# A change to a kernel

A Trainium2 kernel in raw Bass. Each change is traced through the code before it is run; then its result is given, and at the end why.

## The inputs

From the reference program:

~~~python
kernel_name = 'mk_cond_resid_d2_seqx_r2_4a87ed'
_drawn_inputs = setup_inputs
def setup_inputs(seed: int=0):
    np.random.seed(seed)
    _w = jnp.asarray
    def _rec_inputs():
        import jax
        import jax.numpy as jnp
        _rk = jax.random.key(seed)
        x = -0.000125 + 0.9999 * jax.random.normal(jax.random.fold_in(_rk, 1), (4, 1024, 512), jnp.float32)
        _lenS = 1024 - jax.random.randint(jax.random.fold_in(_rk, 7), (4,), 0, max(1, 1024 // 4) + 1, jnp.int32)
        _lenS2 = 1024 - jax.random.randint(jax.random.fold_in(_rk, 8), (4,), 0, max(1, 1024 // 4) + 1, jnp.int32)
        cond_1024 = 0.00513981 + 1.0024 * jax.random.normal(jax.random.fold_in(_rk, 11), (4, 512), jnp.float32)
        return (x, cond_1024)
    x, cond_1024 = _rec_inputs()
    def _L0_cond_setup():
        import jax, jax.numpy as jnp
        import numpy as np
        IN_FEATURES = 512
        OUT_FEATURES = 512
        BATCH = 32
        SEQ = 512
        EPS = 1e-08
        key = jax.random.key(seed)
        k1, k2, k3 = jax.random.split(key, 3)
        Efou = jax.random.normal(k1, (BATCH, SEQ, IN_FEATURES), dtype=jnp.float32)
        y = jax.random.normal(k2, (BATCH, IN_FEATURES), dtype=jnp.float32)
        weight = jax.random.normal(k3, (IN_FEATURES, OUT_FEATURES), dtype=jnp.float32)
        return {'Efou': Efou, 'y': y, 'weight': weight}
    _L0_cond_all = _L0_cond_setup()
    _L0_cond_in = {k: v for k, v in _L0_cond_all.items() if k in ('weight',)}
    del _L0_cond_all
    def _L1_cond_setup():
        import jax, jax.numpy as jnp
        import numpy as np
        D, HS, HE, E, K = (512, 1024, 512, 8, 2)
        B, T = (4, 512)
        N_SHARED = 1
        key = jax.random.key(seed)
        ks = jax.random.split(key, 9)
        g = lambda k, shape, s: jax.random.normal(k, shape, jnp.float32) * s
        return {'x': g(ks[0], (B, T, D), 1.0), 't_emb': g(ks[1], (B, D), 1.0), 'router_W': g(ks[2], (2 * D, E), 0.01), 'router_bias': jnp.zeros((E,), jnp.float32), 'w1': g(ks[3], (D, HS), 0.02), 'w3': g(ks[4], (D, HS), 0.02), 'w2': g(ks[5], (HS, D), 0.02), 'W1e': g(ks[6], (E, D, HE), 0.02), 'W2e': g(ks[7], (E, HE, D), 0.02)}
    _L1_cond_all = _L1_cond_setup()
    _L1_cond_in = {k: v for k, v in _L1_cond_all.items() if k in ('router_W', 'router_bias', 'w1', 'w3', 'w2', 'W1e', 'W2e')}
    del _L1_cond_all
    return {'x': x, 'cond_1024': cond_1024, 'L0_cond_weight': _L0_cond_in['weight'], 'L1_cond_router_W': _L1_cond_in['router_W'], 'L1_cond_router_bias': _L1_cond_in['router_bias'], 'L1_cond_w1': _L1_cond_in['w1'], 'L1_cond_w3': _L1_cond_in['w3'], 'L1_cond_w2': _L1_cond_in['w2'], 'L1_cond_W1e': _L1_cond_in['W1e'], 'L1_cond_W2e': _L1_cond_in['W2e']}
def setup_inputs(seed=0):
    import zlib
    import numpy as np
    out = dict(_drawn_inputs(seed))
    spreads = {'L1_cond_router_bias': (0.0, 0.769)}
    factors = {'L1_cond_router_W': 19.985}
    for name, (base, spread) in spreads.items():
        noise = np.random.default_rng([zlib.crc32(name.encode()), seed]).standard_normal(out[name].shape)
        drawn = base * np.exp(spread * noise) if base else spread * noise
        out[name] = jnp.asarray(drawn.astype(out[name].dtype))
    for name, factor in factors.items():
        out[name] = (out[name] * factor).astype(out[name].dtype)
    return out
~~~

## The kernel

This version passes the check below. Parts that the changes do not touch are left out, as marked.

~~~python
import numpy as np
import concourse.bass as bass
from concourse import mybir
from concourse.alu_op_type import AluOpType as ALU
from contextlib import ExitStack
FP32 = mybir.dt.float32
FP32R = mybir.dt.float32r
INT32 = mybir.dt.int32
ACT = mybir.ActivationFunctionType
AX = mybir.AxisListType
P = 128
BATCH, SEQ, D = 4, 1024, 512
TOK = BATCH * SEQ
DC = D // P
HS = 1024
HC = HS // P
HE = 512
E = 8
K = 2
BLK = 512
NBLK = TOK // BLK
SUB = BLK // P
NT = TOK // P
RING = 4
TILES = K * TOK // P + E - 1
PAIR = 2
PADDED = -(-TILES // PAIR) * PAIR
SLOTS = PADDED * P
TURNS = TILES // RING
PADROWS = P
Q = 32
PADS = (SLOTS - K * TOK) // P
ROW = D + 2
XB = 4
EPS = 1e-8
THIRD = 1.0 / 3.0
PIECE = 1024
HALF = DC * D
EP = E * 2 * HALF // PIECE
WRING = 4
HRING = 2 * WRING
KIB = 1024
C_ID, C_TRI, C_ONE, C_THR, C_REV, C_TIX, C_END = 0, 128, 256, 384, 416, 424, 424 + TILES
def piece_at(n, hc):
    if isinstance(n, int) and n < 2:
        half, m = HC // 2 * n, hc
    elif hc % 2 == 0:
        half, m = HC // 4 * (n + 2), hc // 2
    else:
        return None
    return half * 2 + m, half + m // 2, half + (m + 1) // 2, m % 2
def shared_moe_kernel(nc, xT, w0, condT, router_w, router_b, shared_w, expert_w, consts, tokid, padslots, padrows, out):
    ctx = ExitStack()
    with ctx:
        base = -(-nc.sbuf_base // 128) * 128
        def sb(name, shape, dt, kib):
            return nc.alloc_sbuf_tensor_at(name, [P] + shape, dt, offset=base + int(kib * KIB))
        def sem(name):
            return ctx.enter_context(nc.semaphore(name))
        x1t = sb("x1t", [2, DC, BLK], FP32, 0)
        w13h = sb("w13h", [HC, 2, DC, P], FP32R, 16)
        w13l = sb("w13l", [HC, 2, DC, P], FP32R, 48)
        wmh = sb("wmh", [2, DC, D], FP32R, 80)
        wml = sb("wml", [2, DC, D], FP32R, 96)
        w2h = wmh[:, :, :, :].rearrange("p b c n -> p (b c) n")
        w2l = wml[:, :, :, :].rearrange("p b c n -> p (b c) n")
        xin = sb("xin", [2, DC, BLK], FP32, 144)
# ... lines 68 to 70 left out
        xh = sb("xh", [2, DC, BLK], FP32R, 128)
        xl = sb("xl", [2, DC, BLK], FP32R, 112)
# ... lines 73 to 83 left out
        w0sq = sb("w0sq", [DC, D], FP32, 160)
# ... lines 85 to 90 left out
        w0s = sb("w0s", [DC, D], FP32, 184)
# ... lines 92 to 96 left out
        def small(name, shape, dt=FP32):
            n = 1
            for s in shape:
                n *= s
            t = sb(name, shape, dt, at[0])
            at[0] += -(-n * 4 // 32) * 32 / KIB
            assert base + at[0] * KIB <= nc.sbuf_usable_end
            return t
# ... lines 105 to 110 left out
        mod = small("mod", [DC, BATCH])
        modsq = small("modsq", [DC, BATCH])
        dvar = small("dvar", [DC, BATCH])
        dtmp = small("dtmp", [DC, BATCH])
        dsc = small("dsc", [DC, BATCH])
        rconst = small("rconst", [BATCH, E])
        score = small("score", [NT, E])
# ... lines 118 to 128 left out
        s32 = small("s32", [8, NT])
        pairs = [ctx.enter_context(nc.psum_tensor(f"banks{2 * i}", [P, 2, 512], FP32)) for i in range(4)]
        bank = [pairs[i // 2][:, i % 2, :] for i in range(8)]
        lin_ps, log_ps, misc_ps = bank[0:2], pairs[2], bank[6]
        a_ps, b_ps, o_ps = bank[0:2], bank[2:4], bank[4:8]
        rank_ps = bank[0]
        ht_ps, h_ps, y_ps = bank[0:2], bank[2:4], bank[6:8]
        x1t_d = nc.dram_tensor("x1t_d", [NBLK, P, DC, BLK], FP32)
        x1_d = nc.dram_tensor("x1_d", [TOK, D], FP32)
        xs_d = nc.dram_tensor("xs_d", [SLOTS, ROW], FP32)
        we_d = nc.dram_tensor("we_d", [EP, P, 2, PIECE], FP32R)
        xs_rec = xs_d[0:SLOTS, D:ROW].rearrange("(t p) c -> p t c", p=P).bitcast(INT32)
        small_in = sem("small_in")
        cond_in = sem("cond_in")
        w0_in = [sem(f"w0_in{k}") for k in range(2)]
        pads_in = sem("pads_in")
        xin_in = [sem(f"xin_in{j}") for j in range(2)]
        wraw_in = [sem(f"wraw_in{j}") for j in range(2)]
        xh_ready, xl_ready = sem("xh_ready"), sem("xl_ready")
        wmh_ready, wml_ready = sem("wmh_ready"), sem("wml_ready")
        prep = sem("prep")
        misc_done = sem("misc_done")
        root = sem("root")
        lin_done = sem("lin_done")
        x1t_done = sem("x1t_done")
# ... lines 154 to 157 left out
        w_high, w_split = sem("w_high"), sem("w_split")
        logit_done, score_done = sem("logit_done"), sem("score_done")
# ... lines 160 to 184 left out
        def _(sp):
            for j in range(2):
                sp.sem_inc(x1t_out[j], 16)
                sp.sem_inc(ehl_out[j], 16)
            sp.dma_start(cnd[:, :, :], condT).then_inc(cond_in, 16)
            for k in range(2):
                sp.dma_start(w0s[:, :, k * D // 2:(k + 1) * D // 2], w0[:, :, k * D // 2:(k + 1) * D // 2]).then_inc(w0_in[k], 16)
            sp.dma_start(rw[:, :, :], router_w).then_inc(small_in, 16)
            sp.dma_start(xin[:, 0], xT[0]).then_inc(xin_in[0], 16)
            sp.dma_start(cst[:, :], consts).then_inc(small_in, 16)
            sp.dma_start(rb[:, :], router_b).then_inc(small_in, 16)
            sp.dma_start(tid[:, :], tokid).then_inc(small_in, 16)
            sp.dma_start(xin[:, 1], xT[1]).then_inc(xin_in[1], 16)
            for j in range(2):
                sp.dma_start(wraw[:, j, :], shared_w[j]).then_inc(wraw_in[j], 16)
            sp.dma_start(out[TOK:TOK + PADROWS, :], padrows).then_inc(pads_in, 16)
            for n in range(NBLK):
                j = n % 2
                sp.wait_ge(xh_ready, 4 * n + 4)
                sp.wait_ge(x1t_done, 4 * n + 4 + 2)
                if n < NBLK - 2:
                    sp.dma_start(xin[:, j], xT[n + 2]).then_inc(xin_in[j], 16)
                else:
                    sp.wait_ge(x1t_out[j], 16 + 16)
                    sp.dma_start(xin[:, j], x1t_d[j]).then_inc(xin_in[j], 16)
                sp.dma_start(x1t_d[n], x1t[:, j]).then_inc(x1t_out[j], 16)
                sp.wait_ge(w_split, n + 1)
                sp.dma_start(wraw[:, j, :], shared_w[n + 2]).then_inc(wraw_in[j], 16)
# ... lines 213 to 219 left out
            def load_res(n):
                sp.wait_ge(o_done, 4 * n)
                sp.wait_ge(x1_out, 16 * (P // Q) * (n + 1))
                sp.dma_start(xres[:, :, :], x1_d[bass.ds(n * BLK, BLK), :].rearrange("(s p) d -> p s d", p=P)).then_inc(xres_in, 16)
            def store_out(n):
                sp.wait_ge(o_done, 4 * n + 4)
                sp.dma_start(out[bass.ds(n * BLK, BLK), :].rearrange("(s p) d -> p s d", p=P), outst[:, :, :]).then_inc(out_stored, 16)
            def store_x1(n):
                sp.wait_ge(x1_turned, DC * (n + 1))
                for g in range(P // Q):
                    sp.dma_start(x1_d[n * BLK:(n + 1) * BLK, g * P:(g + 1) * P].rearrange("(a t) d -> t a d", t=Q),
                                 x1tok[g * Q:(g + 1) * Q].rearrange("p a c n -> p a (c n)")).then_inc(x1_out, 16)
            def load_x1t(n, j):
                sp.wait_ge(xh_ready, 4 * (NBLK + n + 1))
                sp.wait_ge(xl_ready, 4 * (NBLK + n + 1))
                sp.wait_ge(x1_turned, DC * (n + 1))
                sp.dma_start(xin[:, j], x1t_d[bass.ds(n + 2, 1)].rearrange("a p c t -> p (a c) t")).then_inc(xin_in[j], 16)
            def move_piece(n, hc):
                q, _, half, j = piece_at(n, hc)
                if q + 1 < EP:
                    sp.wait_ge(ehl_out[1 - j], 16 * half + 16)
                    sp.dma_start(eraw[:, 1 - j, 1], expert_w[q + 1]).then_inc(er_in[1 - j], 16)
                sp.wait_ge(el_ready, q + 1)
                sp.dma_start(we_d[q].rearrange("p s n -> p (s n)").bitcast(FP32), ehl[:, j].bitcast(FP32)).then_inc(ehl_out[j], 16)
            for n in range(NBLK - 2):
                for hc in range(HC):
                    if piece_at(n, hc):
                        move_piece(n, hc)
                    if n == 0 and hc == 0:
                        store_x1(0)
                    if hc == 1:
                        if n:
                            store_out(n - 1)
                        load_res(n)
                    if hc == 5:
                        store_x1(n + 1)
                        load_x1t(n, n % 2)
            def table(row_, r, most):
                return sp.value_load(loads[0:1, row_, r:r + 1], min_val=0, max_val=most)
            def load_weight(i, e, place):
                sp.dma_start(we[:, place, i % 2].rearrange("p a h s c n -> p (a h) (s c n)").bitcast(FP32),
                             we_d[bass.ds(e * 4 + i % 2 * 2, 2)].rearrange("h p s n -> p h (s n)").bitcast(FP32)).then_inc(we_in[i % HRING], 16)
            def load_in_parts(i, e, place):
                for q in range(4):
                    sp.dma_start(we[:, bass.ds(place, 1), i % 2, q // 2, q % 2].rearrange("p a c n -> p (a c n)").bitcast(FP32),
                                 we_d[bass.ds(e * 4 + i % 2 * 2 + q // 2, 1), :, q % 2].rearrange("a p n -> p (a n)").bitcast(FP32)).then_inc(we_in[i % HRING], 16)
                    sp.wait_ge(we_in[i % HRING], 16 + 16 * (q + 1))
                sp.sem_inc(weights_in, 1)
            def weight_loaded(i):
                sp.wait_ge(we_in[i % HRING], 16 * (i // HRING) + 16)
                sp.sem_inc(weights_in, 1)
# ... lines 271 to 308 left out
        def _(pe):
            pe.sem_inc(lin_done, 1)
            pe.sem_inc(mm2_done, 1)
            for o in range(DC):
                if o % 2 == 0:
                    pe.wait_ge(prep, 3 + o // 2)
                for c in range(DC):
                    last = pe.matmul(misc_ps[:, o * BATCH:(o + 1) * BATCH], w0sq[:, c, o * P:(o + 1) * P], modsq[:, c, :],
                                     start=(c == 0), stop=(c == DC - 1))
            last.then_inc(misc_done, 1)
            def condition_logits():
                pe.wait_ge(prep, 5)
                pe.wait_ge(small_in, 64)
                for c in range(DC):
                    last = pe.matmul(misc_ps[:, 16:16 + BATCH * E], ones, condp[:, c].rearrange("p b e -> p (b e)"),
                                     start=(c == 0), stop=(c == DC - 1))
                last.then_inc(misc_done, 1)
            def linear(n, wb, j):
                for o in range(DC):
                    pe.wait_ge(x1t_done, 4 * n + o + 1)
                    for c in range(DC):
                        if o == 0:
                            pe.wait_ge(xl_ready, 4 * n + c + 1)
                        w_hi, w_lo = wmh[:, wb, c, o * P:(o + 1) * P], wml[:, wb, c, o * P:(o + 1) * P]
                        pe.matmul(lin_ps[o % 2][:, :], w_hi, xh[:, j, c, :], start=(c == 0), stop=False)
                        pe.matmul(lin_ps[o % 2][:, :], w_hi, xl[:, j, c, :], start=False, stop=False)
                        last = pe.matmul(lin_ps[o % 2][:, :], w_lo, xh[:, j, c, :], start=False, stop=(c == DC - 1))
                    last.then_inc(lin_done, 1)
            def logits(n, j):
                for o in range(DC):
                    pe.wait_ge(x1t_done, 4 * n + o + 1 + 2)
                    for s in range(SUB):
                        last = pe.matmul(log_ps[s * Q:(s + 1) * Q, n // 4, n % 4 * P:(n % 4 + 1) * P], rwide[:, o * E:o * E + Q],
                                         x1t[:, j, o, s * P:(s + 1) * P], start=(o == 0), stop=(o == DC - 1))
                last.then_inc(log_done, 1)
            for n in range(NBLK):
                if n % 2 == 0:
                    pe.wait_ge(wml_ready, DC * (n // 2 + 1))
                linear(n, n // 2 % 2, n % 2)
                if n:
                    logits(n - 1, (n - 1) % 2)
                else:
                    condition_logits()
            logits(NBLK - 1, 1)
            def up(n, hc, j):
                q = HC * n + hc
                if hc == 0:
                    pe.wait_ge(xl_ready, 4 * (NBLK + n + 1))
                pe.wait_ge(gm_done, q + 1)
                for ps, m in ((a_ps, 0), (b_ps, 1)):
                    for c in range(DC):
                        w_hi, w_lo = w13h[:, hc, m, c, :], w13l[:, hc, m, c, :]
                        pe.matmul(ps[hc % 2][:, :], w_hi, xh[:, j, c, :], start=(c == 0), stop=False)
                        pe.matmul(ps[hc % 2][:, :], w_hi, xl[:, j, c, :], start=False, stop=False)
                        last = pe.matmul(ps[hc % 2][:, :], w_lo, xh[:, j, c, :], start=False, stop=(c == DC - 1))
                last.then_inc(ab_done, 1)
            def down(n, hc):
                q = HC * n + hc
                pe.wait_ge(gl_ready, q + 1)
                if hc == 0:
                    pe.wait_ge(o_done, 4 * n)
                k = hc % 2
                for s in range(SUB):
                    g_hi, g_lo = gh[:, k, s * P:(s + 1) * P], gl[:, k, s * P:(s + 1) * P]
                    pe.matmul(o_ps[s][:, :], g_hi, w2h[:, hc, :], start=(hc == 0), stop=False)
                    pe.matmul(o_ps[s][:, :], g_hi, w2l[:, hc, :], start=False, stop=False)
                    last = pe.matmul(o_ps[s][:, :], g_lo, w2h[:, hc, :], start=False, stop=(hc == HC - 1))
                last.then_inc(down_done, 1)
            def shared_block(n, j):
                for hc in range(HC):
                    up(n, hc, j)
                    if hc:
                        down(n, hc - 1)
                    else:
                        down(n - 1, HC - 1)
            pe.wait_ge(w_split, HC)
            pe.wait_ge(x1t_done, DC * NBLK + 2)
            up(0, 0, 0)
            pe.wait_ge(logit_done, 1)
            for hc in range(1, HC):
                up(0, hc, 0)
                pe.wait_ge(w_split, HC + 1 + (hc - 1) // 2)
                down(0, hc - 1)
            for hc in range(HC):
                if hc == 5:
# ... lines 394 to 407 left out
            def transpose_h(t, k):
                pe.wait_ge(hid_done, t + 1 + 2)
                pe.wait_ge(hidt_done, t + 1)
                for c in range(DC):
                    last = pe.transpose(ht_ps[k % 2][:, c * P:(c + 1) * P], hid[:, k % 2, c * P:(c + 1) * P], ident)
                last.then_inc(th_done, 1)
            def product(ps, high, low, place, m):
                for c in range(DC):
                    w_hi, w_lo = (we[:, bass.ds(place, 1), m, c // 2, part, c % 2, :].rearrange("p a n -> p (a n)") for part in range(2))
                    pe.matmul(ps, high[:, c, :], w_hi, start=(c == 0), stop=False)
                    pe.matmul(ps, high[:, c, :], w_lo, start=False, stop=False)
                    last = pe.matmul(ps, low[:, c, :], w_hi, start=False, stop=(c == DC - 1))
                return last
            def expert_of(t):
                return (pe.value_load(turn_of[0:1, bass.ds(t, 1)], min_val=0, max_val=E - 1),
                        pe.value_load(place_of[0:1, bass.ds(t, 1)], min_val=0, max_val=WRING - 1))
            def matmul1(t, k):
                turn, place = expert_of(t)
                pe.wait_ge(weights_in, 2 * turn + 1)
                pe.wait_ge(xgt_done, t + 1 + 2)
                pe.wait_ge(hid_done, t + 1)
                product(h_ps[k % 2][:, :], xgth[:, k % 2], xgtl[:, k % 2], place, 0).then_inc(mm1_done, 1)
            def matmul2(t, k):
                turn, place = expert_of(t)
                pe.wait_ge(weights_in, 2 * turn + 2)
                pe.wait_ge(hidt_done, t + 1 + 2)
                pe.wait_ge(ys_done, t + 1)
                product(y_ps[k % 2][:, :], hidth[:, k % 2], hidtl[:, k % 2], place, 1).then_inc(mm2_done, 1)
# ... lines 436 to 453 left out
        @block.scalar
        def _(act):
            act.sem_inc(hid_done, 2)
            def x_high(j, c):
                act.activation(xh[:, j, c, :], xin[:, j, c, :], ACT.Copy).then_inc(xh_ready, 1)
            def weight_high(b):
                if b > 1:
                    act.wait_ge(lin_done, 2 * DC * (b - 1) + 1)
                for c in range(DC):
                    act.activation(wmh[:, b % 2, c, :], w0s[:, c, :], ACT.Copy,
                                   scale=mod[:, c, b:b + 1]).then_inc(wmh_ready, 1)
            for k in range(2):
                act.wait_ge(w0_in[k], 16)
            act.wait_ge(prep, 1)
            weight_high(0)
            act.wait_ge(xin_in[0], 16)
            for c in range(DC):
                x_high(0, c)
            act.wait_ge(prep, 6)
            act.activation(dtmp[:, :, :], dvar[:, :, :], ACT.Sqrt).then_inc(root, 1)
            for n in range(NBLK):
                act.wait_ge(xin_in[(n + 1) % 2], 16 * ((n + 1) // 2) + 16)
                act.wait_ge(lin_done, DC * n + 1)
                for c in range(DC):
                    x_high((n + 1) % 2, c)
                if n % 2 == 0 and n + 2 < NBLK:
                    weight_high(n // 2 + 1)
                act.wait_ge(wraw_in[n % 2], 16 * (n // 2) + 16)
                act.activation(w13h[:, n].rearrange("p m c n -> p (m c n)"), wraw[:, n % 2, :], ACT.Copy).then_inc(w_high, 1)
            def w2_high(g):
                act.wait_ge(wraw_in[g % 2], 16 * ((HC + g) // 2) + 16)
                act.wait_ge(lin_done, DC * NBLK + 1)
                act.activation(w2h[:, 2 * g:2 * g + 2, :].rearrange("p b n -> p (b n)"), wraw[:, g % 2, :],
                               ACT.Copy).then_inc(w_high, 1)
            w2_high(0)
            act.wait_ge(logit_done, 1)
            act.activation(score[:, :, :], score[:, :, :], ACT.Sigmoid).then_inc(score_done, 1)
            def gate(n, hc):
                act.wait_ge(ab_done, HC * n + hc + 1)
                act.activation(sil[:, hc % 2, :], a_ps[hc % 2][:, :], ACT.Silu).then_inc(sil_done, 1)
            def hidden_high(n, hc):
                act.wait_ge(gm_done, HC * n + hc + 1 + 2)
                act.activation(gh[:, hc % 2, :], gm[:, hc % 2, :], ACT.Copy).then_inc(gh_ready, 1)
            def next_high(n, hc, j, turn):
                if hc == 2:
                    act.wait_ge(xin_in[(j + 1) % 2], 16 * turn + 16)
                    act.wait_ge(ab_done, HC * n)
                if 2 <= hc < 2 + DC:
                    x_high((j + 1) % 2, hc - 2)
            def piece_high(n, hc):
                if piece_at(n, hc):
                    _, half, _, j = piece_at(n, hc)
                    act.wait_ge(er_in[j], 16 * half + 16)
                    act.activation(ehl[:, j, 0], eraw[:, j, 1], ACT.Copy).then_inc(eh_ready, 1)
            def block_steps(n, j, turn, pieces=True):
                for hc in range(HC):
                    gate(n, hc)
                    if turn is not None:
                        next_high(n, hc, j, turn)
                    hidden_high(n, hc)
                    if pieces:
                        piece_high(n, hc)
            for hc in range(HC):
                gate(0, hc)
                next_high(0, hc, 0, NBLK // 2)
                hidden_high(0, hc)
                if hc in (0, 2, 4):
                    w2_high(1 + hc // 2)
# ... lines 522 to 527 left out
            def load_rows(t, k, turn):
                j = k // PAIR % 2
                for g in range(P // Q):
                    act.dma_start(xg[g * Q:(g + 1) * Q, k % RING:k % RING + PAIR].rearrange("p t a n -> p (t a) n"),
                                  xs_d[bass.ds(t * P, PAIR * P), g * P:(g + 1) * P].rearrange("(a r) d -> r a d", r=Q)).then_inc(xg_in[j], 16)
            block_steps(NBLK - 1, 1, None, False)
            def take_x(t, k):
                act.wait_ge(xturn_done, t + 1)
                act.activation(xgth[:, k % 2], xgt[:, k % 2], ACT.Copy).then_inc(xgth_done, 1)
# ... lines 537 to 553 left out
        def _(dve):
            steps = [0]
            def then(ins):
                steps[0] += 1
                ins.then_inc(step, 1)
                dve.wait_ge(step, steps[0])
# ... lines 560 to 564 left out
            dve.wait_ge(cond_in, 16)
            dve.tensor_scalar(mod[:, :, :], cnd[:, :, :], float(np.float32(1.0) / np.sqrt(np.float32(D))), None, ALU.mult).then_inc(prep, 1)
            dve.wait_ge(prep, 1)
            dve.tensor_tensor(modsq[:, :, :], mod[:, :, :], mod[:, :, :], ALU.mult).then_inc(prep, 1)
            for k in range(2):
                half = slice(k * D // 2, (k + 1) * D // 2)
                dve.wait_ge(w0_in[k], 16)
                dve.tensor_tensor(w0sq[:, :, half], w0s[:, :, half], w0s[:, :, half], ALU.mult).then_inc(prep, 1)
            def x_low(m, j, c):
                dve.wait_ge(xh_ready, DC * m + c + 1)
                dve.tensor_tensor(xl[:, j, c, :], xin[:, j, c, :], xh[:, j, c, :].bitcast(FP32), ALU.subtract).then_inc(xl_ready, 1)
            def weight_low(b, c):
                dve.wait_ge(wmh_ready, DC * b + c + 1)
                dve.scalar_tensor_tensor(wml[:, b % 2, c, :], w0s[:, c, :], mod[:, c, b:b + 1],
                                         wmh[:, b % 2, c, :].bitcast(FP32), ALU.mult, ALU.subtract).then_inc(wml_ready, 1)
            for c in range(DC):
                weight_low(0, c)
            for c in range(DC):
                x_low(0, 0, c)
            dve.wait_ge(small_in, 64)
            dve.tensor_tensor(condp[:, :, :, :], cnd[:, :, :].unsqueeze(3).to_broadcast([P, DC, BATCH, E]),
                              rw[:, DC:2 * DC, :].unsqueeze(2).to_broadcast([P, DC, BATCH, E]), ALU.mult).then_inc(prep, 1)
            dve.wait_ge(misc_done, 1)
            dve.tensor_scalar(dvar[:, :, :].rearrange("p c b -> p (c b)"), misc_ps[:, 0:DC * BATCH], EPS, None,
                              ALU.add).then_inc(prep, 1)
            dve.wait_ge(root, 1)
            then(dve.reciprocal(dsc[:, :, :], dtmp[:, :, :]))
            then(dve.tensor_tensor(dtmp[:, :, :], dsc[:, :, :], dsc[:, :, :], ALU.mult))
            then(dve.tensor_tensor(dtmp[:, :, :], dtmp[:, :, :], dvar[:, :, :], ALU.mult))
            then(dve.tensor_scalar(dtmp[:, :, :], dtmp[:, :, :], -0.5, 1.5, ALU.mult, ALU.add))
            then(dve.tensor_tensor(dsc[:, :, :], dsc[:, :, :], dtmp[:, :, :], ALU.mult))
            for n in range(NBLK):
                j = n % 2
                for o in range(DC):
                    dve.wait_ge(lin_done, DC * n + o + 1 + 1)
                    if o == 0:
                        dve.wait_ge(x1t_out[j], 16 * (n // 2) + 16)
                        if n > 1:
                            dve.wait_ge(log_done, n - 1)
                    dve.scalar_tensor_tensor(x1t[:, j, o, :], lin_ps[o % 2][:, :], dsc[:, o, n // 2:n // 2 + 1],
                                             xin[:, j, o, :], ALU.mult, ALU.add).then_inc(x1t_done, 1)
                    if j == 0 and n + 2 < NBLK:
                        weight_low(n // 2 + 1, o)
                    for c in (range(o, o + 1) if n == 0 else ((), (), (0,), (1, 2, 3))[o]):
                        x_low(n + 1, (n + 1) % 2, c)
                dve.wait_ge(w_high, n + 1)
                w_hi = w13h[:, n].rearrange("p m c n -> p (m c n)").bitcast(FP32)
                dve.tensor_tensor(w13l[:, n].rearrange("p m c n -> p (m c n)"), wraw[:, j, :], w_hi, ALU.subtract).then_inc(w_split, 1)
            def w2_low(g):
                dve.wait_ge(w_high, HC + g + 1)
                dve.tensor_tensor(w2l[:, 2 * g:2 * g + 2, :].rearrange("p b n -> p (b n)"), wraw[:, g % 2, :],
                                  w2h[:, 2 * g:2 * g + 2, :].rearrange("p b n -> p (b n)").bitcast(FP32),
                                  ALU.subtract).then_inc(w_split, 1)
            w2_low(0)
            dve.wait_ge(misc_done, 2)
            then(dve.tensor_copy(rconst[:, :, :].rearrange("p b e -> p (b e)"), misc_ps[:, 16:16 + BATCH * E]))
            dve.wait_ge(log_done, NBLK)
            for half in range(2):
                then(dve.transpose(logq[:, half * NT // 2:(half + 1) * NT // 2, :].rearrange("p t e -> p (t e)"), log_ps[:, half, :]))
            dve.tensor_tensor(score[:, :, :].rearrange("p (b t) e -> p b t e", b=BATCH),
                              logq[:, :, 0:E].rearrange("p (b t) e -> p b t e", b=BATCH),
                              rconst[:, :, :].unsqueeze(2).to_broadcast([P, BATCH, NT // BATCH, E]), ALU.add).then_inc(logit_done, 1)
            def product(n, hc):
                dve.wait_ge(sil_done, HC * n + hc + 1)
                dve.scalar_tensor_tensor(gm[:, hc % 2, :], sil[:, hc % 2, :], THIRD, b_ps[hc % 2][:, :], ALU.mult, ALU.mult).then_inc(gm_done, 1)
            def hidden_low(n, hc):
                dve.wait_ge(gh_ready, HC * n + hc + 1)
                dve.tensor_tensor(gl[:, hc % 2, :], gm[:, hc % 2, :], gh[:, hc % 2, :].bitcast(FP32), ALU.subtract).then_inc(gl_ready, 1)
# ... lines 633 to 640 left out
            def turn_x1(n, j, c):
                if c == 0:
                    if isinstance(n, int) and n < 2:
                        if n:
                            dve.wait_ge(x1_out, 16 * (P // Q) * n)
                    else:
                        dve.wait_ge(out_stored, 16 * (n - 1))
                dve.transpose(x1tok[:, :, c, :], xin[:, j, c, :].rearrange("p (a t) -> p a t", t=Q)).then_inc(x1_turned, 1)
            def block_step(n, hc, j, more):
                product(n, hc)
                if more and 2 <= hc < 2 + DC:
                    x_low(NBLK + n + 1, (j + 1) % 2, hc - 2)
                hidden_low(n, hc)
                if more and hc in (4, 5):
                    turn_x1(n + 1, (j + 1) % 2, 2 * hc - 8)
                    turn_x1(n + 1, (j + 1) % 2, 2 * hc - 7)
            def row(r, shape=(NT, E), dt=None):
                v = rt[:, r, :] if dt is None else rt[:, r, :].bitcast(dt)
                return v.rearrange("p (a b) -> p a b", b=shape[1])
            def per_tile(v):
                return v.unsqueeze(2).to_broadcast([P, NT, E])
            def per_expert(v):
                return v.unsqueeze(1).to_broadcast([P, NT, E])
            SEL, KEY, CHOICE, MASK = 0, 1, (2, 3), 4
# ... lines 665 to 694 left out
            WITHIN, TOTAL, PING, PONG, POS = 0, 1, 5, 6, 7
            def scan_tiles():
                src = TOTAL
                for d, dst in ((1, PING), (2, PONG), (4, PING), (8, PONG), (16, PING)):
                    dve.tensor_copy(row(dst)[:, 0:d, :], row(src)[:, 0:d, :])
                    then(dve.tensor_tensor(row(dst)[:, d:NT, :], row(src)[:, d:NT, :], row(src)[:, 0:NT - d, :], ALU.add))
                    src = dst
# ... lines 702 to 738 left out
            def slot_rows():
                for k in range(K):
                    then(dve.tensor_tensor(row(PONG), row(CHOICE[k]), row(POS), ALU.mult))
                    then(dve.tensor_reduce(s32[:, 0, :], row(PONG), AX.X, ALU.add))
                    then(dve.tensor_copy(sadr[:, k, :], s32[:, 0, :]))
                    dve.sem_inc(sadr_done, 1)
# ... lines 745 to 764 left out
                def pick(row_, wanted, values):
                    then(dve.tensor_tensor(match, turn.unsqueeze(1).to_broadcast([P, E, E]),
                                           wanted.unsqueeze(2).to_broadcast([P, E, E]), ALU.is_equal))
                    then(dve.tensor_tensor(match, match, values.unsqueeze(1).to_broadcast([P, E, E]), ALU.mult))
                    then(dve.tensor_reduce(o8[:, 5, :], match, AX.X, ALU.add))
                    return dve.tensor_copy(loads[:, row_, :], o8[:, 5, :])
# ... lines 771 to 786 left out
            def piece_low(n, hc):
                if piece_at(n, hc):
                    q, _, _, j = piece_at(n, hc)
                    dve.wait_ge(eh_ready, q + 1)
                    dve.tensor_tensor(ehl[:, j, 1], eraw[:, j, 1], ehl[:, j, 0].bitcast(FP32), ALU.subtract).then_inc(el_ready, 1)
            for hc in range(HC):
                block_step(0, hc, 0, True)
                if hc == 0:
                    for c in range(DC):
                        turn_x1(0, 0, c)
                if hc in (0, 2, 4):
                    w2_low(1 + hc // 2)
                if hc == 5:
                    dve.wait_ge(score_done, 1)
                    then(dve.tensor_tensor(row(SEL), score[:, :, :], per_expert(rb[:, :]), ALU.add))
                if hc == 6:
# ... lines 803 to 840 left out
            def turn_x(t, k, turn):
                if k % PAIR == 0:
                    dve.wait_ge(xg_in[k // PAIR % 2], 16 * (P // Q) * (turn + 1))
                dve.transpose(xgt[:, k % 2].rearrange("p c (a r) -> p a c r", r=Q),
                              xg[:, k % RING].rearrange("p a (c n) -> p a c n", n=Q)).then_inc(xturn_done, 1)
            def take_x(t, k):
                dve.wait_ge(xgth_done, t + 1)
                dve.tensor_tensor(xgtl[:, k % 2], xgt[:, k % 2], xgth[:, k % 2].bitcast(FP32), ALU.subtract).then_inc(xgt_done, 1)
            def take_h(t, k):
                dve.wait_ge(hidth_done, t + 1)
                dve.tensor_tensor(hidtl[:, k % 2].rearrange("p c n -> p (c n)"), ht_ps[k % 2][:, :],
                                  hidth[:, k % 2].rearrange("p c n -> p (c n)").bitcast(FP32), ALU.subtract).then_inc(hidt_done, 1)
            def take_y(t, k, reused=True):
                dve.wait_ge(mm2_done, t + 1 + 1)
                if reused:
                    for h in range(2):
                        dve.wait_ge(added[h], 16 * (t + 1 - RING))
                dve.tensor_scalar(ys[:, k % RING, :], y_ps[k % 2][:, :], slot[:, bass.ds(t, 1), 1].bitcast(FP32), None,
                                  ALU.mult).then_inc(ys_done, 1)
# ... lines 860 to 888 left out
        def _(pool):
            IO = bass.IndirectOffsetOnAxis
            def load_row(i):
                n, a = i // SUB, i % SUB
                if a == 0:
                    pool.wait_ge(x1_out, 16 * (P // Q) * (n + 1))
                pool.dma_start(xrow[:, i % XB, 0:D],
                               x1_d[n * BLK:(n + 1) * BLK, :].rearrange("(s a t) d -> a s t d", a=SUB, t=Q)[a]).then_inc(xrow_in[i % XB], 16)
            def put_row(i, k):
                b, turn = i % XB, i // XB
                if k == 0:
                    pool.wait_ge(xrow_in[b], 16 * turn + 16)
                else:
                    pool.wait_ge(xrow_out[b], 16 * (K * turn + k))
                pool.tensor_copy(xrow[:, b, D:ROW].bitcast(INT32), rec[:, k, i, :]).then_inc(rec_put, 1)
                pool.wait_ge(rec_put, K * (i - i % 2) + 2 * k + i % 2 + 1)
                pool.indirect_dma_start(xs_d[:, :], IO(sadr[:, k, i:i + 1], 0), xrow[:, b, :], None).then_inc(xrow_out[b], 16)
            def row_free(i):
                pool.wait_ge(xrow_out[i % XB], 16 * K * (i // XB + 1))
            pool.wait_ge(tables_done, 3)
            pool.wait_ge(sadr_done, K)
            pool.wait_ge(pad_done, 1)
            pool.dma_start(xrow[:, XB - 1, 0:D], padrows).then_inc(zero_in, 16)
            pool.dma_start(xrow[:, XB - 1, D:ROW].bitcast(INT32), padslots[:, 0:2]).then_inc(zero_in, 16)
            for i in range(XB - 1):
                load_row(i)
            pool.wait_ge(zero_in, 32)
            for g in range(PADS):
                if g:
                    pool.wait_ge(pad_out, 16 * g)
                pool.indirect_dma_start(xs_d[:, :], IO(padr[:, g:g + 1], 0), xrow[:, XB - 1, :], None).then_inc(pad_out, 16)
            pool.wait_ge(pad_out, 16 * PADS)
            load_row(XB - 1)
            for i in range(0, NT, 2):
                for k in range(K):
                    put_row(i, k)
                    put_row(i + 1, k)
                for m in (i, i + 1):
                    if m + XB < NT:
                        row_free(m)
                        load_row(m + XB)
            pool.wait_ge(halved, 2)
            out_half = out.rearrange("t (h d) -> (t h) d", h=2)
            def scatter(t):
                pool.wait_ge(ys_done, t + 1 + 2)
                for h in range(2):
                    if t:
                        pool.wait_ge(added[h], 16 * t)
                    pool.indirect_dma_start(out_half, IO(row2[:, h, t:t + 1], 0), ys[:, t % RING, h * D // 2:(h + 1) * D // 2], None,
                                            compute_op=ALU.add).then_inc(added[h], 16)
            pool.wait_ge(out_stored, 16 * NBLK)
            for t in range(TILES):
                scatter(t)
def _by_partition(a, chunks):
    a = a.reshape(*a.shape[:-2], chunks, P, a.shape[-1])
    return np.ascontiguousarray(np.swapaxes(a, -3, -2))
# ... lines 945 to 956 left out
def kernel(**inputs):
# ... lines 958 to 960 left out
    xT = a["x"].reshape(NBLK, BLK, D).transpose(0, 2, 1)
# ... lines 962 to 980 left out
    args = {n: nc.dram_tensor(n, v.shape, mybir.dt.from_np(v.dtype), kind="ExternalInput").ap() for n, v in arrays.items()}
    out = nc.dram_tensor("out", (TOK + PADROWS, D), FP32, kind="ExternalOutput").ap()
# ... lines 983 to 986 left out
~~~

## The check

Each version is built for the chip and then run in the instruction-level simulator with its race detector on. The run must end, and the outputs must be finite and agree with the reference within bounds. A version can fail by a data race, a semaphore race, a deadlock, NaN or inf, wrong values, a read of memory that it has not written, or a refusal by the build. The simulator fills memory that was never written with NaN and refuses most reads of bytes that still belong to an earlier tile. The race detector takes semaphore waits and drains, with what follows from them, as order. Queue order serves between TensorE's matmuls and transposes, except in the row-tile case below; on another engine it does not order a compute instruction's write after an earlier compute instruction's read, whatever the distance. It also counts as data races, when nothing orders them, two engines on one PSUM bank and 32-partition quadrant, reads included; two matmuls from different row tiles of one tiling mode into one bank and quadrant; and two Pool instructions in which different Q7 cores both read or both write the same 16 partitions, the cores being counted from each operand's start partition. A wait on an engine's compute instruction covers its earlier compute instructions. Most reads of SBUF or PSUM bytes last written under another tensor's name are refused, padding included.

## Change 1, to the kernel above

~~~diff
--- before.py
+++ after.py
@@ -129,7 +129,7 @@
         s32 = small("s32", [8, NT])
         pairs = [ctx.enter_context(nc.psum_tensor(f"banks{2 * i}", [P, 2, 512], FP32)) for i in range(4)]
         bank = [pairs[i // 2][:, i % 2, :] for i in range(8)]
-        lin_ps, log_ps, misc_ps = bank[0:2], pairs[2], bank[6]
+        lin_ps, log_ps, misc_ps = bank[0:4] + bank[7:8], pairs[2], bank[6]
         a_ps, b_ps, o_ps = bank[0:2], bank[2:4], bank[4:8]
         rank_ps = bank[0]
         ht_ps, h_ps, y_ps = bank[0:2], bank[2:4], bank[6:8]
@@ -140,7 +140,9 @@
         xs_rec = xs_d[0:SLOTS, D:ROW].rearrange("(t p) c -> p t c", p=P).bitcast(INT32)
         small_in = sem("small_in")
         cond_in = sem("cond_in")
-        w0_in = [sem(f"w0_in{k}") for k in range(2)]
+        w0_in = [sem(f"w0_in{c}") for c in range(DC)]
+        x0_in = [sem(f"x0_in{c}") for c in range(DC)]
+        square_done = sem("square_done")
         pads_in = sem("pads_in")
         xin_in = [sem(f"xin_in{j}") for j in range(2)]
         wraw_in = [sem(f"wraw_in{j}") for j in range(2)]
@@ -187,10 +189,10 @@
                 sp.sem_inc(x1t_out[j], 16)
                 sp.sem_inc(ehl_out[j], 16)
             sp.dma_start(cnd[:, :, :], condT).then_inc(cond_in, 16)
-            for k in range(2):
-                sp.dma_start(w0s[:, :, k * D // 2:(k + 1) * D // 2], w0[:, :, k * D // 2:(k + 1) * D // 2]).then_inc(w0_in[k], 16)
+            for c in range(DC):
+                sp.dma_start(w0s[:, c, :], w0[:, c, :]).then_inc(w0_in[c], 16)
+            sp.sem_inc(xin_in[0], 16)
             sp.dma_start(rw[:, :, :], router_w).then_inc(small_in, 16)
-            sp.dma_start(xin[:, 0], xT[0]).then_inc(xin_in[0], 16)
             sp.dma_start(cst[:, :], consts).then_inc(small_in, 16)
             sp.dma_start(rb[:, :], router_b).then_inc(small_in, 16)
             sp.dma_start(tid[:, :], tokid).then_inc(small_in, 16)
@@ -245,11 +247,12 @@
                 for hc in range(HC):
                     if piece_at(n, hc):
                         move_piece(n, hc)
-                    if n == 0 and hc == 0:
+                    if n == 0 and hc == 1:
                         store_x1(0)
-                    if hc == 1:
-                        if n:
-                            store_out(n - 1)
+                    if n == 0 and hc == 2:
+                        load_res(0)
+                    if n and hc == 1:
+                        store_out(n - 1)
                         load_res(n)
                     if hc == 5:
                         store_x1(n + 1)
@@ -309,30 +312,45 @@
         def _(pe):
             pe.sem_inc(lin_done, 1)
             pe.sem_inc(mm2_done, 1)
-            for o in range(DC):
-                if o % 2 == 0:
-                    pe.wait_ge(prep, 3 + o // 2)
-                for c in range(DC):
-                    last = pe.matmul(misc_ps[:, o * BATCH:(o + 1) * BATCH], w0sq[:, c, o * P:(o + 1) * P], modsq[:, c, :],
-                                     start=(c == 0), stop=(c == DC - 1))
-            last.then_inc(misc_done, 1)
+            def demodulation():
+                pe.wait_ge(prep, 2)
+                pe.wait_ge(square_done, DC)
+                for o in range(DC):
+                    for c in range(DC):
+                        last = pe.matmul(misc_ps[:, o * BATCH:(o + 1) * BATCH], w0sq[:, c, o * P:(o + 1) * P], modsq[:, c, :],
+                                         start=(c == 0), stop=(c == DC - 1))
+                last.then_inc(misc_done, 1)
             def condition_logits():
-                pe.wait_ge(prep, 5)
+                pe.wait_ge(prep, 3)
                 pe.wait_ge(small_in, 64)
                 for c in range(DC):
                     last = pe.matmul(misc_ps[:, 16:16 + BATCH * E], ones, condp[:, c].rearrange("p b e -> p (b e)"),
                                      start=(c == 0), stop=(c == DC - 1))
                 last.then_inc(misc_done, 1)
-            def linear(n, wb, j):
+            def part(n, o, c, j):
+                ps = lin_ps[(DC * n + o) % 5][:, :]
+                w_hi, w_lo = wmh[:, 0, c, o * P:(o + 1) * P], wml[:, 0, c, o * P:(o + 1) * P]
+                pe.matmul(ps, w_hi, xh[:, j, c, :], start=(c == 0), stop=False)
+                pe.matmul(ps, w_hi, xl[:, j, c, :], start=False, stop=False)
+                return pe.matmul(ps, w_lo, xh[:, j, c, :], start=False, stop=(c == DC - 1))
+            def first_linear():
+                for c in range(DC):
+                    pe.wait_ge(wml_ready, c + 1)
+                    pe.wait_ge(xl_ready, c + 1)
+                    for o in range(DC):
+                        last = part(0, o, c, 0)
+                        if c == DC - 1:
+                            last.then_inc(lin_done, 1)
+                    if c == DC - 2:
+                        demodulation()
+            def linear(n, j):
                 for o in range(DC):
-                    pe.wait_ge(x1t_done, 4 * n + o + 1)
+                    if DC * n + o >= 5:
+                        pe.wait_ge(x1t_done, DC * n + o - 5 + 1 + 2)
                     for c in range(DC):
                         if o == 0:
                             pe.wait_ge(xl_ready, 4 * n + c + 1)
-                        w_hi, w_lo = wmh[:, wb, c, o * P:(o + 1) * P], wml[:, wb, c, o * P:(o + 1) * P]
-                        pe.matmul(lin_ps[o % 2][:, :], w_hi, xh[:, j, c, :], start=(c == 0), stop=False)
-                        pe.matmul(lin_ps[o % 2][:, :], w_hi, xl[:, j, c, :], start=False, stop=False)
-                        last = pe.matmul(lin_ps[o % 2][:, :], w_lo, xh[:, j, c, :], start=False, stop=(c == DC - 1))
+                        last = part(n, o, c, j)
                     last.then_inc(lin_done, 1)
             def logits(n, j):
                 for o in range(DC):
@@ -341,15 +359,12 @@
                         last = pe.matmul(log_ps[s * Q:(s + 1) * Q, n // 4, n % 4 * P:(n % 4 + 1) * P], rwide[:, o * E:o * E + Q],
                                          x1t[:, j, o, s * P:(s + 1) * P], start=(o == 0), stop=(o == DC - 1))
                 last.then_inc(log_done, 1)
-            for n in range(NBLK):
-                if n % 2 == 0:
-                    pe.wait_ge(wml_ready, DC * (n // 2 + 1))
-                linear(n, n // 2 % 2, n % 2)
-                if n:
-                    logits(n - 1, (n - 1) % 2)
-                else:
+            first_linear()
+            for n in range(1, NBLK):
+                linear(n, n % 2)
+                if n == 1:
                     condition_logits()
-            logits(NBLK - 1, 1)
+                logits(n - 1, (n - 1) % 2)
             def up(n, hc, j):
                 q = HC * n + hc
                 if hc == 0:
@@ -381,12 +396,15 @@
                         down(n, hc - 1)
                     else:
                         down(n - 1, HC - 1)
-            pe.wait_ge(w_split, HC)
-            pe.wait_ge(x1t_done, DC * NBLK + 2)
+            pe.wait_ge(w_split, 1)
+            pe.wait_ge(x1t_done, DC * NBLK - 1 + 2)
             up(0, 0, 0)
-            pe.wait_ge(logit_done, 1)
+            logits(NBLK - 1, 1)
             for hc in range(1, HC):
+                pe.wait_ge(w_split, hc + 1)
                 up(0, hc, 0)
+                if hc == 1:
+                    pe.wait_ge(logit_done, 1)
                 pe.wait_ge(w_split, HC + 1 + (hc - 1) // 2)
                 down(0, hc - 1)
             for hc in range(HC):
@@ -454,30 +472,25 @@
         @block.scalar
         def _(act):
             act.sem_inc(hid_done, 2)
-            def x_high(j, c):
-                act.activation(xh[:, j, c, :], xin[:, j, c, :], ACT.Copy).then_inc(xh_ready, 1)
-            def weight_high(b):
-                if b > 1:
-                    act.wait_ge(lin_done, 2 * DC * (b - 1) + 1)
-                for c in range(DC):
-                    act.activation(wmh[:, b % 2, c, :], w0s[:, c, :], ACT.Copy,
-                                   scale=mod[:, c, b:b + 1]).then_inc(wmh_ready, 1)
-            for k in range(2):
-                act.wait_ge(w0_in[k], 16)
-            act.wait_ge(prep, 1)
-            weight_high(0)
-            act.wait_ge(xin_in[0], 16)
+            def x_high(j, c, scale=1.0):
+                act.activation(xh[:, j, c, :], xin[:, j, c, :], ACT.Copy, scale=scale).then_inc(xh_ready, 1)
             for c in range(DC):
-                x_high(0, c)
-            act.wait_ge(prep, 6)
-            act.activation(dtmp[:, :, :], dvar[:, :, :], ACT.Sqrt).then_inc(root, 1)
+                act.dma_start(xin[:, 0, c, :], xT[0, :, c, :]).then_inc(x0_in[c], 16)
+            act.wait_ge(prep, 2)
+            act.activation(dtmp[:, :, :], modsq[:, :, :], ACT.Sqrt).then_inc(root, 1)
+            for c in range(DC):
+                act.wait_ge(w0_in[c], 16)
+                act.activation(wmh[:, 0, c, :], w0s[:, c, :], ACT.Copy).then_inc(wmh_ready, 1)
+                act.wait_ge(x0_in[c], 16)
+                x_high(0, c, mod[:, c, 0:1])
             for n in range(NBLK):
                 act.wait_ge(xin_in[(n + 1) % 2], 16 * ((n + 1) // 2) + 16)
                 act.wait_ge(lin_done, DC * n + 1)
                 for c in range(DC):
-                    x_high((n + 1) % 2, c)
-                if n % 2 == 0 and n + 2 < NBLK:
-                    weight_high(n // 2 + 1)
+                    x_high((n + 1) % 2, c, mod[:, c, (n + 1) // 2:(n + 1) // 2 + 1] if n + 1 < NBLK else 1.0)
+                if n == 0:
+                    act.wait_ge(prep, 4)
+                    act.activation(dtmp[:, :, :], dvar[:, :, :], ACT.Sqrt).then_inc(root, 1)
                 act.wait_ge(wraw_in[n % 2], 16 * (n // 2) + 16)
                 act.activation(w13h[:, n].rearrange("p m c n -> p (m c n)"), wraw[:, n % 2, :], ACT.Copy).then_inc(w_high, 1)
             def w2_high(g):
@@ -486,8 +499,6 @@
                 act.activation(w2h[:, 2 * g:2 * g + 2, :].rearrange("p b n -> p (b n)"), wraw[:, g % 2, :],
                                ACT.Copy).then_inc(w_high, 1)
             w2_high(0)
-            act.wait_ge(logit_done, 1)
-            act.activation(score[:, :, :], score[:, :, :], ACT.Sigmoid).then_inc(score_done, 1)
             def gate(n, hc):
                 act.wait_ge(ab_done, HC * n + hc + 1)
                 act.activation(sil[:, hc % 2, :], a_ps[hc % 2][:, :], ACT.Silu).then_inc(sil_done, 1)
@@ -515,6 +526,9 @@
                         piece_high(n, hc)
             for hc in range(HC):
                 gate(0, hc)
+                if hc == 1:
+                    act.wait_ge(logit_done, 1)
+                    act.activation(score[:, :, :], score[:, :, :], ACT.Sigmoid).then_inc(score_done, 1)
                 next_high(0, hc, 0, NBLK // 2)
                 hidden_high(0, hc)
                 if hc in (0, 2, 4):
@@ -566,28 +580,26 @@
             dve.tensor_scalar(mod[:, :, :], cnd[:, :, :], float(np.float32(1.0) / np.sqrt(np.float32(D))), None, ALU.mult).then_inc(prep, 1)
             dve.wait_ge(prep, 1)
             dve.tensor_tensor(modsq[:, :, :], mod[:, :, :], mod[:, :, :], ALU.mult).then_inc(prep, 1)
-            for k in range(2):
-                half = slice(k * D // 2, (k + 1) * D // 2)
-                dve.wait_ge(w0_in[k], 16)
-                dve.tensor_tensor(w0sq[:, :, half], w0s[:, :, half], w0s[:, :, half], ALU.mult).then_inc(prep, 1)
             def x_low(m, j, c):
                 dve.wait_ge(xh_ready, DC * m + c + 1)
                 dve.tensor_tensor(xl[:, j, c, :], xin[:, j, c, :], xh[:, j, c, :].bitcast(FP32), ALU.subtract).then_inc(xl_ready, 1)
-            def weight_low(b, c):
-                dve.wait_ge(wmh_ready, DC * b + c + 1)
-                dve.scalar_tensor_tensor(wml[:, b % 2, c, :], w0s[:, c, :], mod[:, c, b:b + 1],
-                                         wmh[:, b % 2, c, :].bitcast(FP32), ALU.mult, ALU.subtract).then_inc(wml_ready, 1)
+            def scaled_low(m, c):
+                dve.wait_ge(xh_ready, DC * m + c + 1)
+                dve.scalar_tensor_tensor(xl[:, m % 2, c, :], xin[:, m % 2, c, :], mod[:, c, m // 2:m // 2 + 1],
+                                         xh[:, m % 2, c, :].bitcast(FP32), ALU.mult, ALU.subtract).then_inc(xl_ready, 1)
             for c in range(DC):
-                weight_low(0, c)
+                dve.wait_ge(wmh_ready, c + 1)
+                dve.tensor_tensor(wml[:, 0, c, :], w0s[:, c, :], wmh[:, 0, c, :].bitcast(FP32), ALU.subtract).then_inc(wml_ready, 1)
+                scaled_low(0, c)
             for c in range(DC):
-                x_low(0, 0, c)
+                scaled_low(1, c)
             dve.wait_ge(small_in, 64)
             dve.tensor_tensor(condp[:, :, :, :], cnd[:, :, :].unsqueeze(3).to_broadcast([P, DC, BATCH, E]),
                               rw[:, DC:2 * DC, :].unsqueeze(2).to_broadcast([P, DC, BATCH, E]), ALU.mult).then_inc(prep, 1)
             dve.wait_ge(misc_done, 1)
             dve.tensor_scalar(dvar[:, :, :].rearrange("p c b -> p (c b)"), misc_ps[:, 0:DC * BATCH], EPS, None,
                               ALU.add).then_inc(prep, 1)
-            dve.wait_ge(root, 1)
+            dve.wait_ge(root, 2)
             then(dve.reciprocal(dsc[:, :, :], dtmp[:, :, :]))
             then(dve.tensor_tensor(dtmp[:, :, :], dsc[:, :, :], dsc[:, :, :], ALU.mult))
             then(dve.tensor_tensor(dtmp[:, :, :], dtmp[:, :, :], dvar[:, :, :], ALU.mult))
@@ -601,12 +613,13 @@
                         dve.wait_ge(x1t_out[j], 16 * (n // 2) + 16)
                         if n > 1:
                             dve.wait_ge(log_done, n - 1)
-                    dve.scalar_tensor_tensor(x1t[:, j, o, :], lin_ps[o % 2][:, :], dsc[:, o, n // 2:n // 2 + 1],
+                    dve.scalar_tensor_tensor(x1t[:, j, o, :], lin_ps[(DC * n + o) % 5][:, :], dsc[:, o, n // 2:n // 2 + 1],
                                              xin[:, j, o, :], ALU.mult, ALU.add).then_inc(x1t_done, 1)
-                    if j == 0 and n + 2 < NBLK:
-                        weight_low(n // 2 + 1, o)
-                    for c in (range(o, o + 1) if n == 0 else ((), (), (0,), (1, 2, 3))[o]):
-                        x_low(n + 1, (n + 1) % 2, c)
+                    for c in (() if n == 0 else ((), (), (0,), (1, 2, 3))[o]):
+                        if n + 1 < NBLK:
+                            scaled_low(n + 1, c)
+                        else:
+                            x_low(n + 1, (n + 1) % 2, c)
                 dve.wait_ge(w_high, n + 1)
                 w_hi = w13h[:, n].rearrange("p m c n -> p (m c n)").bitcast(FP32)
                 dve.tensor_tensor(w13l[:, n].rearrange("p m c n -> p (m c n)"), wraw[:, j, :], w_hi, ALU.subtract).then_inc(w_split, 1)
@@ -791,9 +804,9 @@
                     dve.tensor_tensor(ehl[:, j, 1], eraw[:, j, 1], ehl[:, j, 0].bitcast(FP32), ALU.subtract).then_inc(el_ready, 1)
             for hc in range(HC):
                 block_step(0, hc, 0, True)
-                if hc == 0:
-                    for c in range(DC):
-                        turn_x1(0, 0, c)
+                if hc < 2:
+                    turn_x1(0, 0, 2 * hc)
+                    turn_x1(0, 0, 2 * hc + 1)
                 if hc in (0, 2, 4):
                     w2_low(1 + hc // 2)
                 if hc == 5:
@@ -905,6 +918,9 @@
                 pool.indirect_dma_start(xs_d[:, :], IO(sadr[:, k, i:i + 1], 0), xrow[:, b, :], None).then_inc(xrow_out[b], 16)
             def row_free(i):
                 pool.wait_ge(xrow_out[i % XB], 16 * K * (i // XB + 1))
+            for c in range(DC):
+                pool.wait_ge(w0_in[c], 16)
+                pool.tensor_tensor(w0sq[:, c, :], w0s[:, c, :], w0s[:, c, :], ALU.mult).then_inc(square_done, 1)
             pool.wait_ge(tables_done, 3)
             pool.wait_ge(sadr_done, K)
             pool.wait_ge(pad_done, 1)
~~~

### Trace

1. The hunks in order.
 - `lin_ps` goes from banks 0-1 to banks 0, 1, 2, 3, 7. `log_ps` stays on 4-5 and `misc_ps` on 6.
 - `w0_in` becomes four semaphores; `x0_in` (four) and `square_done` are new.
 - SP loads `w0s` by chunk. The first `xin[:, 0]` load moves to ACT's queue, and SP adds 16 to `xin_in[0]` instead.
 - SP's `store_x1(0)` moves to hc 1 and `load_res(0)` to hc 2.
 - PE: `demodulation` runs inside a c-outer `first_linear`; `linear` runs five banks deep on `wmh[:, 0]`; `condition_logits` follows `linear(1)`; `logits(7)` follows `up(0, 0, 0)`; the `w_split` waits become finer.
 - ACT: `mod` scales x, not w0. An early Sqrt is added, and the sigmoid moves behind gate(0,1).
 - DVE: `scaled_low`, unscaled `wml`, prep counts down to 4, `root` 2, and `turn_x1(0)` split over hc 0 and 1.
 - Pool squares `w0s`.

2. Is the arithmetic the same? Before, the weights were `w0s*mod[b]`, with b = n//2. Now xh is `xin*mod[:, c, n//2]` rounded, and xl is `xin*mod - xh`. The contraction index is c on both sides, so the product is unchanged. The residual still adds raw `xin`. For n = 7, ACT uses scale 1.0 on block 8, which is `x1t_d[0]`, and DVE uses `x_low`; the column `mod[:, c, 4]` is never formed. `next_high` keeps the default 1.0. Values agree.

3. Prep and root counts. Increments are mod 1, modsq 2, condp 3, dvar 4. PE's `demodulation` waits 2, `condition_logits` waits 3, and ACT's second Sqrt waits 4. ACT's first Sqrt reads `modsq` after prep 2 and raises `root` to 1; the second raises it to 2, which DVE awaits before reading `dtmp`. Are the two writes of `dtmp` ordered? Sqrt 1 precedes `x_high(0, c)` on ACT, DVE waits on `xh_ready`, and prep 4 comes later on DVE. ACT waits for that, and the chain closes.

4. Start-up deadlock? `first_linear` c = 0..2 needs `wml_ready` 3 and `xl_ready` 3, which DVE makes from ACT's `wmh_ready` and `xh_ready`. Then `demodulation` needs `square_done` 4, and Pool needs only `w0_in`. DVE goes on through `scaled_low(1, c)`, needing `xh_ready` 8; ACT reaches that in n = 0 with `xin_in[1]` 16 and `lin_done` 1, which is the initial increment. Then condp, `misc_done` 1, dvar, prep 4, Sqrt, `root` 2. No cycle.

5. `xin[:, 0]`. `xin_in[0]` starts at 16 by the SP increment. ACT never waits for 16 there; its first wait on it is 32 at n = 1, which also needs the n = 0 load. That load waits `xh_ready` 4, which ACT raises only after all four `x0_in`, and `x1t_done` 6, which follows DVE's `scaled_low` and residual reads. At n = 7 ACT wants 80: 16 plus loads at n = 0, 2, 4, 6. The count fits.

6. Bank reuse. Let q = 4n + o. q = 4 uses bank 7 for the first time. q = 5 waits `x1t_done` 3, and with the bias of 2 that is x1t 0 done, the last reader of bank 0. q = 11 waits 9, x1t 6 done, index 1. q = 31 waits 29, x1t 26 done, index 1. DVE reads `(DC * n + o) % 5`, the same index. `first_linear` holds four open groups in four different banks, so no start flag clears another's bits. The demodulation goes to bank 6.

7. Does `condition_logits` collide with DVE's dvar read of bank 6? It waits only prep 3 and `small_in` 64, and prep 3 comes before dvar. But `linear(1)` o = 1, earlier on PE, waits `x1t_done` 3, and x1t 0 comes after dvar on DVE. Closed by that wait.

8. Buffers under the loop. xh: ACT at n = 1 waits `lin_done` 5, so all of block 0 is done before xh[0] is rewritten. xl: `scaled_low(n + 1)` follows `lin_done` 4n + 4 or more, past block n - 1. x1t: n = 2 waits `log_done` 1, and PE gives it after `linear(1)`. `linear(2)` needs at most x1t 6, which does not need `log_done`; x1t(7) needs `log_done` 6, given by `logits(5)` after `linear(6)`. No cycle.

9. Hand-over to the shared stage. `up(0, 0, 0)` writes banks 0 and 2; `x1t_done` 33 means q = 0..30 are read, covering q = 30 in bank 0 and q = 27 in bank 2. `logits(7)` waits 34, so bank 1 is free before `up(0, 1, 0)`. `xl_ready` 36 covers block 8. `up(0, hc)` waits `w_split` hc + 1, exactly w13l[hc]. `down(0, 0)` writes banks 4-7 after `logit_done`, which follows both `log_ps` transposes and the rconst copy; bank 7's last reader was q = 29.

10. ACT no longer waits `logit_done` before gate(0,0). Deadlock? `up(0, 0)` needs only biased `gm_done`; DVE's score needs `logits(7)`, which follows `up(0, 0)` on PE. hidden_high(0,0) waits for DVE's product, after score; nothing there needs the sigmoid, which DVE awaits at hc 5. It ends.

11. Does writing `sil` earlier hit live bytes? `sil`, `logq` and `rwide` have left-out addresses. ACT can now write `sil[0]` while PE reads x1t[1] and DVE writes `logq`. Over x1t[1]: the printed ACT path to gate(0,0) never awaited the store of x1t block 7, so an overlap there would already have raced; `sil` is not there. Over `logq` the printed lines do not decide.

12. turn and store. `turn_x1(0, 0, 2..3)` comes at DVE hc 1, and `store_x1(0)` waits `x1_turned` 4. Before it SP does `move_piece(0, 1)`, needing DVE's hc 1 piece only. DVE hc 4 waits `x1_out` 64, issued before `load_res(0)`. `load_x1t(0, 0)` waits `x1_turned` 4 before overwriting `xin[:, 0]`. No cycle, no overwrite.

13. New Pool work. `tensor_tensor` on fp32 SBUF, all 128 partitions from 0, so each Q7 core keeps its own 16; the Trainium skill's GPSIMD page assigns core k that slice. `w0sq` is read by PE after `square_done` 4. `w2h` and `w2l` overwrite `wmh`/`wml` after `lin_done` 33, the last linear.

14. Weighing. No printed line shows a fault. The riskiest access is the early `sil` write, whose address against `logq` is unseen; the bank hand-over of `up(0, 0, 0)` is closed by `pe.wait_ge(x1t_done, DC * NBLK - 1 + 2)`. A pass is forecast, with a data race over unseen aliasing as the main remaining risk.

Verdict before the run: it passes the check (chance of passing: 82 in 100).

### Result

The version passed the check. It also gave the right result on a Trainium2 chip.

## Why change 1 passed

A near version failed with a data race:

~~~text
PsumBankConflict: PSUM bank conflict (core 0): DVE READ(banks6) and the earlier PE WRITE(banks6) both use PSUM bank 6, partitions 0-31, and nothing orders them: the earlier instruction is PE instruction #67 and engine DVE is only synchronized with PE instructions through #52.
Prior Instruction I-1173 :  PE Matmult out=[dt.float32@banks6_set+16:[[1024, 128], [1, 32]]] in=[dt.float32@condp_74_set+64:[[128, 128], [1, 32]], dt.float32@cst_83_set+256:[[495, 128], [1, 128]]] start_tensor_calc=False stop_tensor_calc=False tile_size=(128, 128) tile_position=(0, 0) 
[cut]
~~~

From that version to this one:

~~~diff
--- before.py
+++ after.py
@@ -361,7 +361,8 @@
                 last.then_inc(log_done, 1)
             first_linear()
-            condition_logits()
             for n in range(1, NBLK):
                 linear(n, n % 2)
+                if n == 1:
+                    condition_logits()
                 logits(n - 1, (n - 1) % 2)
             def up(n, hc, j):
~~~

The easiest place to break is PSUM bank 6. `misc_ps` holds both the demodulation sums, which DVE reads to make `dvar`, and the conditioning logits, which PE writes in `condition_logits`. That function waits only `prep` 3 and `small_in` 64, and DVE raises `prep` to 3 with `condp`, before the `dvar` read. Its own waits therefore do not order PE's write after that read.

What orders it is the place of the call. In `linear(1, 1)`, o = 1 gives index 5, so PE waits `x1t_done` 3. With the bias of 2 that is the first `x1t` write, which DVE issues after `dvar`, through `root` 2 and the `dsc` steps. `condition_logits` follows on PE's queue.

The near version called `condition_logits()` straight after `first_linear()`, before any `x1t_done` wait. The message names a PE Matmult into `banks6` with `condp` as input and a DVE read of `banks6` that nothing orders. Counting matmuls, #52 is the last of the demodulation (36 + 16), which `misc_done` 1 covers, and #67 is the third of `condition_logits`; so the read is the `dvar` one. The rule, that two engines on one bank and quadrant need an order, reads included, comes from the check and the PSUM page of the Trainium skill; the message applies it.

The trace in hindsight. The forecast was right. Step 7 decided it: it found that `prep` 3 comes before `dvar` and closed the gap with the `x1t_done` 3 wait in `linear(1)`, the very order the near version lacked.

Step 12 has a false detail: "`move_piece(0, 1)`, needing DVE's hc 1 piece only". It also waits `ehl_out[1 - j]` for 16 * half + 16, an earlier piece's store; no cycle follows. Step 10 says that `up(0, 0)` needs only `gm_done`; it also waits `w_split` 1, `x1t_done` 33 and `xl_ready` 36, none of which needs the sigmoid, so its conclusion stands.

Step 11 rested on left-out addresses for `sil` and `logq`; the pass settles that doubt for the simulator, and the correct chip result agrees with it. The last step's ranking of the `sil` write as riskiest is not borne out: the near version failed at bank 6.

To carry over. When work that shares a PSUM bank with another engine's read is moved to a new place in TensorE's queue, check that a wait ahead of the new place covers that read, since the function's own waits may cover only its inputs.
